# A change to a kernel

A Trainium2 kernel in raw Bass. Each change is traced through the code before it is run; then its result is given, and at the end why.

## The inputs

From the reference program:

~~~python
kernel_name = 'mk_seq_preln_d2_jaxref_r8_4d83df'
~~~

The reference program's inputs, by name, type and shape:

~~~text
L0_attn_x: float32 [4, 1024, 128]
L0_attn_W: float32 [128, 256]
L0_ffn_Wr: float32 [128, 8]
L0_ffn_br: float32 [8]
L0_ffn_ln_g: float32 [128]
L0_ffn_ln_b: float32 [128]
L0_ffn_W1: float32 [8, 128, 512]
L0_ffn_b1: float32 [8, 512]
L0_ffn_W2: float32 [8, 512, 128]
L0_ffn_b2: float32 [8, 128]
L1_attn_wq: float32 [128, 128]
L1_attn_wk: float32 [128, 128]
L1_attn_wv: float32 [128, 128]
L1_attn_wo: float32 [128, 128]
L1_ffn_router_w: float32 [128, 16]
L1_ffn_router_b: float32 [16]
L1_ffn_w1: float32 [16, 128, 256]
L1_ffn_b1: float32 [16, 256]
L1_ffn_w2: float32 [16, 256, 128]
L1_ffn_b2: float32 [16, 128]
~~~

## The kernel

This version passes the check below. Parts that the changes do not touch are left out, as marked.

~~~python
from contextlib import ExitStack
import concourse.bass as bass
from concourse import mybir
ALU = mybir.AluOpType
ACT = mybir.ActivationFunctionType
F32 = mybir.dt.float32
F16 = mybir.dt.float16
BF16 = mybir.dt.bfloat16
U32 = mybir.dt.uint32
AX_X = mybir.AxisListType.X
ds = bass.ds
P = 128
EPS = 1e-5
WS = 8.0
PBIAS = 6.931471805599453
def build(nc, L0_attn_x, L0_attn_W, L0_ffn_Wr, L0_ffn_br, L0_ffn_ln_g, L0_ffn_ln_b, L0_ffn_W1, L0_ffn_b1,
          L0_ffn_W2, L0_ffn_b2, L1_attn_wq, L1_attn_wk, L1_attn_wv, L1_attn_wo, L1_ffn_router_w,
          L1_ffn_router_b, L1_ffn_w1, L1_ffn_b1, L1_ffn_w2, L1_ffn_b2, out):
    B, S, D = L0_attn_x.shape
    NT = B * S // P
    TB = 4
    N = TB * P
    NB = NT // TB
    JT = S // P
    E0, _, F0 = L0_ffn_W1.shape
    E1, _, F1 = L1_ffn_w1.shape
    SCORE = 1.0 / float((D / 16) ** 0.5)
    assert D == P and NB == 2 * B and JT == 2 * TB and E0 * F0 == E1 * F1 and E0 == JT
    G = 2
    GT = NT // G
    GB = GT // TB
    QG = -(-(GT + E0 - 1) // TB)
    ST = QG * TB
    QUADS = G * QG
    NI0 = F0 // P
    NI1 = F1 // P
    LAG = 2
# ... lines 38 to 42 left out
    with ExitStack() as ctx:
# ... lines 44 to 47 left out
        ps = ctx.enter_context(nc.psum_tensor("ps", [P, 8, N], F32))
        x = sb("x", [P, NT, D])
        xT_hi = sb("xT_hi", [P, NT * P], F16)
        xT_lo = sb("xT_lo", [P, NT * P], F16)
# ... lines 52 to 56 left out
        W_raw = sb("W_raw", [P, 2 * D])
        W_hi = sb("W_hi", [P, 2 * D], F16)
        W_lo = sb("W_lo", [P, 2 * D], F16)
# ... lines 60 to 68 left out
        EF = E0 * F0
        W2_AT = LAG * NI1
        w1_hi = sb("w1_hi", [P, EF], F16)
        w1_lo = sb("w1_lo", [P, EF], F16)
        w2_parts = sb("w2_parts", [P, W2_AT + EF // P, 2, P], F16)
        w2_hi, w2_lo = w2_parts[:, :, 0], w2_parts[:, :, 1]
        stage_a = sb("stage_a", [P, EF])
# ... lines 76 to 80 left out
        mv = sb("mv", [P, NT, 2])
# ... lines 82 to 86 left out
        rs = sb("rs", [P, NT])
        rs2 = sb("rs2", [P, NT])
        nmr = sb("nmr", [P, NT])
        ve = sb("ve", [P, NT])
# ... lines 91 to 128 left out
        xT32 = sb("xT32", [P, 2, N])
# ... lines 130 to 164 left out
        raw_w2 = stage_b[:].rearrange("p (k n) -> p k n", n=P)
# ... lines 166 to 179 left out
        in_x = [sem(f"in_x{b}") for b in range(B)]
# ... lines 181 to 188 left out
        n1 = sem("n1")
        n2 = sem("n2")
        a_t = sem("a_t")
        a_hi = sem("a_hi")
        a_lo = sem("a_lo")
# ... lines 194 to 202 left out
        scattered = [sem(f"scattered{g}") for g in range(G)]
        gath = [sem(f"gath{b}") for b in range(B)]
# ... lines 205 to 214 left out
        s2_mm = sem("s2_mm")
# ... lines 216 to 229 left out
        W_split = sem("W_split")
        W_hi_done = sem("W_hi_done")
        mv_ready = sem("mv_ready")
# ... lines 233 to 235 left out
        mv_copied = sem("mv_copied")
        sqrt_done = sem("sqrt_done")
        normed = sem("normed")
        transposed = sem("transposed")
        hi_made = sem("hi_made")
        t32_made = sem("t32_made")
        lo_made = sem("lo_made")
# ... lines 243 to 249 left out
        routed_mm = sem("routed_mm")
# ... lines 251 to 257 left out
        ew_hi = sem("ew_hi")
        ew_lo = sem("ew_lo")
        ew_scaled = sem("ew_scaled")
# ... lines 261 to 293 left out
        x3_done = sem("x3_done")
# ... lines 295 to 302 left out
        def turn_bank(i, k):
            return i if k == 0 else i % 4
# ... lines 305 to 308 left out
        def after(engine, semaphore, count):
            if not (isinstance(count, int) and count <= 0):
                engine.wait_ge(semaphore, count)
# ... lines 312 to 314 left out
        def _(sp):
            for b in range(B):
                sp.dma_start(x[:, JT * b:JT * (b + 1), :], x_in[b]).then_inc(in_x[b], 16)
                if b == 0:
                    sp.dma_start(W_raw[:], L0_attn_W).then_inc(in_W, 16)
# ... lines 320 to 332 left out
            sp.dma_start(stage_a[:].rearrange("p (e f) -> p e f", e=E0), L0_ffn_W1.rearrange("e d f -> d e f")).then_inc(in_w1, 16)
# ... lines 334 to 341 left out
            for q in range(QUADS + 2):
                if q < QUADS:
# ... lines 344 to 348 left out
                    sp.dma_start(xs_t[:, q % 2], xs_dram[g][k * N:(k + 1) * N, :].rearrange("(t p) d -> p t d", p=P)).then_inc(in_xs[q % 2], 16)
                if q == 1:
                    sp.wait_ge(ew_lo, E0)
                    sp.dma_start(stage_a[:].rearrange("p (e f) -> p e f", e=E1), L1_ffn_w1.rearrange("e d f -> d e f")).then_inc(in_w1, 16)
# ... lines 353 to 359 left out
            sp.wait_ge(yadd, B)
            for b in range(B):
                sp.dma_start(x2_nat[b], x[:, JT * b:JT * (b + 1), :]).then_inc(x2_out, 16)
            sp.wait_ge(x2_out, 16 * B)
            sp.wait_ge(ew_lo, E0 + 3)
            for b in range(B):
                sp.dma_start(stage_a[:, b * S:(b + 1) * S], x2_per[b]).then_inc(x2_in, 16)
            for i in range(NB):
                sp.wait_ge(acc_done, (i + 1) * E1)
# ... lines 369 to 372 left out
        def _(pool):
# ... lines 374 to 378 left out
            nc.gpsimd.iota(iota_i[:], [[1, E1]], channel_multiplier=0).then_inc(pool_zero, 1)
# ... lines 380 to 403 left out
            pool.wait_ge(zinit, 16 * G * (ST // JT))
            for g in range(G):
# ... lines 406 to 409 left out
            for g in range(G):
# ... lines 411 to 415 left out
            pool.wait_ge(ew_hi, E0 + 3)
            nc.gpsimd.tensor_tensor(w1_lo[:].rearrange("d (e c p) -> d e c p", e=E1, c=NI1),
                                    stage_a[:].rearrange("d (e p c) -> d e c p", e=E1, c=NI1),
                                    w1_hi[:].rearrange("d (e c p) -> d e c p", e=E1, c=NI1), ALU.subtract).then_inc(ew_lo, 1)
            nc.gpsimd.tensor_tensor(w2_lo[:, W2_AT:], raw_w2, w2_hi[:, W2_AT:], ALU.subtract).then_inc(ew_lo, 1)
            nc.gpsimd.tensor_tensor(w2_lo[:, 0:W2_AT], raw_w2[:, EF // P - W2_AT:], w2_hi[:, 0:W2_AT],
                                    ALU.subtract).then_inc(ew_lo, 1)
            def probabilities(b):
                for v in range(1, 2 * JT, 2):
                    pool.wait_ge(p_hi_odd, b * JT + v // 2 + 1)
                    nc.gpsimd.tensor_tensor(pr_lo[:, v // JT, v % JT, :], prob32[v % 4], pr_hi[:, v // JT, v % JT, :],
                                            ALU.subtract).then_inc(p_lo_odd, 1)
            probabilities(0)
            with pool.Fori(1, B) as b:
                probabilities(b)
            def low_parts(f):
                for q in range(QS):
# ... lines 433 to 436 left out
                    nc.gpsimd.tensor_tensor(h_lo[:, q, 1, :], h32[:, (q % 2) * 2 + 1, :], h_hi[:, q, 1, :],
                                            ALU.subtract).then_inc(hlo_odd, 1)
# ... lines 439 to 442 left out
        def _(act):
            act.wait_ge(pool_const, POOL_CONSTS)
            act.wait_ge(in_W, 16)
            nc.scalar.mul(W_hi[:], W_raw[:], WS).then_inc(W_hi_done, 1)
            def deviations(variance, cols):
                nc.scalar.activation(sd[:, cols], variance, ACT.Sqrt, bias=eps_c[:]).then_inc(sqrt_done, 1)
            def normals(i, n):
                act.wait_ge(scale_ready, n)
                for t in range(TB):
                    tile = i * TB + t
                    ins = nc.scalar.activation(xh[:, i % 2, t, :], x[:, tile, :], ACT.Identity, bias=nmr[:, tile:tile + 1],
# ... lines 454 to 461 stand in the diff
                    h = j % 2
                    act.wait_ge(hg_done, j + 1)
                    after(act, scanned, j - 1)
                    hidden, gates_in = ps[:, 4 + 2 * h, :], ps[:, 5 + 2 * h, :]
                    nc.scalar.activation(wA[:, h, :], gates_in, ACT.Sigmoid, scale=-1.0 / WS)
                    nc.scalar.activation(wB[:, h, :], gates_in, ACT.Sigmoid, scale=1.0 / WS)
                    nc.scalar.activation(wC[:, h, :], hidden, ACT.Sigmoid, scale=1.0 / WS)
                    nc.scalar.activation(wD[:, h, :], hidden, ACT.Identity, scale=1.0 / WS, bias=half[:]).then_inc(gates, 1)
                j = i + 3
                if 0 <= j < NB:
# ... lines 472 to 480 stand in the diff
            deviations(ve[:], everything)
            for i in range(NB):
                act.wait_ge(p_t, i + 1)
                after(act, rt_mm, i - 1)
                nc.scalar.copy(xT32[:, i % 2, :], ps[:, i % 2, :]).then_inc(p_t32, 1)
                if i == 0:
                    act.wait_ge(in_w1, 16)
                    act.wait_ge(in_w2, 16)
                e = slice(i * F0, (i + 1) * F0)
                nc.scalar.mul(w1_hi[:, e].rearrange("d (c p) -> d c p", c=NI0), stage_a[:, e].rearrange("d (p c) -> d c p", c=NI0), WS)
                nc.scalar.mul(w2_hi[:, W2_AT + i * NI0:W2_AT + (i + 1) * NI0], raw_w2[:, i * NI0:(i + 1) * NI0],
                              WS).then_inc(ew_hi, 1)
# ... lines 493 to 497 left out
            def features(q, par):
                act.wait_ge(xs_tr, q + 1)
                after(act, xglo_done, q - 1)
                nc.scalar.activation(xg[:, par, :], ps[:, par, :], ACT.Identity, scale=ln_g[:], bias=ln_b[:]).then_inc(xg_done, 1)
                act.wait_ge(xg_done, q + 1)
                after(act, s1_mm, (q - 1) * TB)
                nc.scalar.copy(xg_hi[:, par], xg[:, par, :]).then_inc(xghi_done, 1)
            def quad(q, par, next_features=True):
                for t in range(TB):
# ... lines 507 to 509 left out
                    after(act, s2_mm, q * TB + t - TB + 1)
                    nc.scalar.activation(s_hi[:, t].rearrange("p c n -> p (c n)"), ps[:, 2 + t, :],
                                         ACT.Relu).then_inc(shi_done, 1)
            def scaled_weights(k):
                for weights, loaded in ((stage_a, in_w1), (stage_b, in_w2)):
                    act.wait_ge(loaded, 32)
                    nc.scalar.mul(weights[:, ds(k * N, N)], weights[:, ds(k * N, N)], WS).then_inc(ew_scaled, 1)
            act.wait_ge(in_rows, 64)
            nc.scalar.mul(b1_rowsv, b1_rawv, WS).then_inc(rows_hi, 1)
            nc.scalar.mul(b2_rows[:], b2_raw, WS * WS).then_inc(rows_hi, 1)
# ... lines 520 to 526 left out
            quad(QUADS - 2, 0)
            quad(QUADS - 1, 1, next_features=False)
            def experts():
                def steps(f):
                    for q in range(QS):
                        s = f * QS + q
                        for ic in range(NI1):
                            slot = (q % 2) * 2 + ic
                            act.wait_ge(g1_done, s * NI1 + ic + 1)
                            if not (isinstance(f, int) and s < 2):
                                act.wait_ge((hlo_done, hlo_odd)[ic], s - 1)
                            e = (f % (E1 // QS)) * QS + q
                            nc.scalar.activation(h32[:, slot, :], ps[:, slot, :], ACT.Gelu, scale=1.0 / WS,
                                                 bias=b1[:, ds(e, 1), ic]).then_inc(act_done, 1)
                        act.wait_ge(act_done, s * NI1 + 1)
                        if not (isinstance(f, int) and s < QS):
                            act.wait_ge(g2_done, s - QS + 1)
                        nc.scalar.copy(h_hi[:, q, 0, :], h32[:, (q % 2) * 2, :]).then_inc(hhi_done, 1)
                steps(0)
                with act.Fori(1, STEPS // QS) as f:
# ... lines 547 to 575 stand in the diff
                    hc = m % 2
                    if m == 0:
                        after(act, st_mm, b * 2 * JT)
                    nc.scalar.mul((q_hi if m < 2 else k_hi)[:, hc * N:(hc + 1) * N], ps[:, qk_bank(m), :],
                                  SCORE / WS if m < 2 else 1.0 / WS).then_inc(qk_hi, 1)
            def normalised(b):
                after(act, o_lo_done, b)
                for qt in range(JT):
                    act.wait_ge(o_rcp, b * JT + qt + 1)
                    nc.scalar.activation(o32[:, qt, :], ps[:, 6 + qt % 2, 0:D], ACT.Identity,
                                         scale=osum[:, qt:qt + 1]).then_inc(o_norm, 1)
                act.wait_ge(o_norm, b * JT + JT)
                after(act, wo_mm, b)
                nc.scalar.copy(o_hi, o32[:]).then_inc(o_hi_done, 1)
            def probabilities(b):
                for u in range(2 * JT + 1):
                    if u < 2 * JT:
                        act.wait_ge(st_mm, b * 2 * JT + u + 1)
                        after(act, (p_lo_even, p_lo_odd)[u % 2], b * JT + u // 2 - 1)
                        nc.scalar.activation(prob32[u % 4], ps[:, u % 4, :], ACT.Exp, bias=pbias_c[:]).then_inc(p_exp, 1)
                    if u % 2 == 1:
                        v = u - 1
                        act.wait_ge(p_exp, b * 2 * JT + v + 1)
                        if v == 0:
                            after(act, pv_mm, b * JT)
                        nc.scalar.copy(pr_hi[:, v // JT, v % JT, :], prob32[v % 4]).then_inc(p_hi_even, 1)
                    if u in (5, 7):
                        hc = (u - 5) // 2
                        act.wait_ge(vp_mm, b * 2 + hc + 1)
                        nc.scalar.mul(v_hi[:, hc * TB:(hc + 1) * TB, 0:D], ps[:, 4 + hc, :].rearrange("p (t d) -> p t d", t=TB),
                                      1.0 / WS).then_inc(vp_hi, 1)
            group_features(0)
            queries_keys(0)
            group_features(1)
            act.wait_ge(ew_lo, E0 + 3)
            probabilities(0)
            with act.Fori(1, B) as b:
# ... lines 613 to 622 stand in the diff
                    after(act, b2_mm, i - 1)
                    nc.scalar.copy(cT[0:E1, i % 2, :], ps[0:E1, 6 + i % 2, :]).then_inc(cT_cp, 1)
            for g in range(G):
                act.wait_ge(shifted1, g + 1)
                nc.scalar.activation(ex, exm, ACT.Exp).then_inc(exp_done, 1)
                if g > 0:
                    transposed_weights(g - 1)
            transposed_weights(G - 1)
            experts()
        @block.vector
        def _(dve):
# ... lines 634 to 636 left out
            def split_experts(first, last):
                for e in range(first, last):
                    sl, slots = slice(e * F0, (e + 1) * F0), slice(W2_AT + e * NI0, W2_AT + (e + 1) * NI0)
                    dve.wait_ge(ew_hi, e + 1)
                    STT(out=w1_lo[:, sl].rearrange("d (c p) -> d c p", c=NI0),
                        in0=stage_a[:, sl].rearrange("d (p c) -> d c p", c=NI0), scalar=WS,
                        in1=w1_hi[:, sl].rearrange("d (c p) -> d c p", c=NI0), op0=ALU.mult, op1=ALU.subtract)
                    STT(out=w2_lo[:, slots], in0=raw_w2[:, e * NI0:(e + 1) * NI0], scalar=WS, in1=w2_hi[:, slots], op0=ALU.mult,
                        op1=ALU.subtract).then_inc(ew_lo, 1)
# ... lines 646 to 650 left out
            TT, TS, STT = nc.vector.tensor_tensor, nc.vector.tensor_scalar, nc.vector.scalar_tensor_tensor
            def token_statistics(b):
# ... lines 653 to 655 left out
                for t in range(JT):
                    ins = nc.vector.bn_aggr(mv[:, b * JT + t, :], st8[:, t, :])
                counted[0] += 1
                ins.then_inc(mv_ready, 1)
                dve.wait_ge(mv_ready, counted[0])
            def inverse_root(res, variance, cols, n):
                dve.wait_ge(sqrt_done, n)
                link(nc.vector.reciprocal(r0[:, cols], sd[:, cols]))
                link(TT(nt1[:, cols], r0[:, cols], r0[:, cols], ALU.mult))
                link(STT(out=nt2[:, cols], in0=variance, scalar=EPS, in1=nt1[:, cols], op0=ALU.add, op1=ALU.mult))
                link(TS(nt3[:, cols], nt2[:, cols], -0.5, 1.5, ALU.mult, ALU.add))
                link(TT(res[:, cols], r0[:, cols], nt3[:, cols], ALU.mult))
            def shift(cols):
                STT(out=nmr[:, cols], in0=mv[:, cols, 0], scalar=-1.0, in1=rs[:, cols], op0=ALU.mult,
                    op1=ALU.mult).then_inc(scale_ready, 1)
# ... lines 671 to 685 stand in the diff
                    link(TT(wC[:, h, :], wC[:, h, :], wD[:, h, :], ALU.max))
                    link(TT(wB[:, h, :], wB[:, h, :], wC[:, h, :], ALU.mult))
                    after(dve, back_t, i - 1)
# ... lines 689 to 699 stand in the diff
                    xb = x[:, j * TB:(j + 1) * TB, :].rearrange("p t d -> p (t d)")
                    TT(xb, ps[:, 2 + j % 2, :], xb, ALU.add).then_inc(x_added, 1)
# ... lines 702 to 711 stand in the diff
            for i in range(NB):
                for t in range(i * TB, (i + 1) * TB):
                    ins = normal(xn_tile(t), t, rs)
                ins.then_inc(n2, 1)
            def over(ap, n, like):
                return ap.unsqueeze(2).to_broadcast([P, n, like])
            def route(g):
                tiles = slice(g * GT, (g + 1) * GT)
                dve.wait_ge(rt_mm, GB * (g + 1))
                raw = ps[:, 2 + g, 0:GT * E0].rearrange("p (t e) -> p t e", t=GT)
                link(TT(num0[:], raw, over(unscale[:, tiles], GT, E0), ALU.mult))
                link(TT(lg0[:], num0[:], br[0][:].unsqueeze(1).to_broadcast([P, GT, E0]), ALU.add))
                link(nc.vector.tensor_reduce(top0[:], lg0[:], AX_X, ALU.max))
                TT(exm0[:], lg0[:], over(top0[:], GT, E0), ALU.subtract).then_inc(shifted, 1)
                link(TT(eq0[:], lg0[:], over(top0[:], GT, E0), ALU.is_equal))
                iob = iom[:].unsqueeze(1).to_broadcast([P, GT, E0])
                link(TT(num0[:], eq0[:], iob, ALU.mult))
                link(nc.vector.tensor_reduce(first0[:], num0[:], AX_X, ALU.min))
                TT(oh_bf[:], iob, over(first0[:], GT, E0), ALU.is_equal).then_inc(oh_done, 1)
# ... lines 731 to 734 left out
                link(TS(gate[:, tiles], rden0[:], 1.0 / (WS * WS), None, ALU.mult))
            def sort_positions(g):
# ... lines 737 to 741 left out
                link(nc.vector.tensor_tensor_scan(flat(cum[:]), flat(notfirst[:]), flat(tot[:]), 0.0, ALU.mult, ALU.add))
                link(TT(big[:, :, 0:GT], cum[:, :, GT - 1:GT].to_broadcast([P, E0, GT]),
                        kf[:].unsqueeze(1).to_broadcast([P, E0, GT]), ALU.is_gt))
                link(nc.vector.tensor_reduce(ntile[:], big[:, :, 0:GT], AX_X, ALU.add))
                link(nc.vector.tensor_tensor_scan(ends[:], ones8[:], ntile[:], 0.0, ALU.mult, ALU.add))
                link(TT(starts[:], ends[:], ntile[:], ALU.subtract))
                link(TT(rank[:], cum[:], tot[:], ALU.subtract))
                link(TT(rank[:], before, rank[:], ALU.add))
                link(STT(out=rank[:], in0=starts[:].unsqueeze(2).to_broadcast([P, E0, GT]), scalar=float(P), in1=rank[:],
                         op0=ALU.mult, op1=ALU.add))
                link(TT(cum[:].rearrange("p e t -> p t e"), oh_bf[:], rank[:].rearrange("p e t -> p t e"), ALU.mult))
                link(nc.vector.tensor_reduce(posf[:], cum[:].rearrange("p e t -> p t e"), AX_X, ALU.add))
                nc.vector.tensor_copy(pos[:, g * GT:(g + 1) * GT], posf[:]).then_inc(pos_done, 1)
                link(TT(big[:].rearrange("p e j -> p j e"), ends[:].unsqueeze(1).to_broadcast([P, ST, E0]),
                        jf[:].unsqueeze(2).to_broadcast([P, ST, E0]), ALU.is_le))
                tiles = slice(g * ST, (g + 1) * ST)
                link(nc.vector.tensor_reduce(texf[:, tiles], big[:].rearrange("p e j -> p j e"), AX_X, ALU.add))
                link(TS(texf[:, tiles], texf[:, tiles], float(E0 - 1), None, ALU.min))
                nc.vector.tensor_copy(tex[:, tiles], texf[:, tiles]).then_inc(tex_done, 1)
            dve.wait_ge(in_small, 16 * 8)
            dve.wait_ge(pool_const, POOL_CONSTS)
            link(TS(iom[:], iota_e[:, 0:E0], float(E0), None, ALU.subtract))
            link(TS(erow[ROW_LO:ROW_LO + E0, :], erow[ROW_LO:ROW_LO + E0, :], float(ROW_LO), None, ALU.subtract))
            split_experts(0, 3)
            for g in range(G):
# ... lines 767 to 772 left out
            low = slice(ROW_LO, ROW_LO + E0)
            STT(out=b1_rowsv[low], in0=b1_rawv[low], scalar=WS, in1=b1_rowsv[low], op0=ALU.mult,
                op1=ALU.subtract).then_inc(rows_lo, 1)
            STT(out=b2_rows[low], in0=b2_raw[low], scalar=WS * WS, in1=b2_rows[low], op0=ALU.mult,
                op1=ALU.subtract).then_inc(rows_lo, 1)
            def features(q, par):
                dve.wait_ge(xghi_done, q + 1)
                TT(xg_lo[:, par], xg[:, par, :], xg_hi[:, par], ALU.subtract).then_inc(xglo_done, 1)
                after(dve, s2_mm, (q - 1) * TB)
                TS(selq[:, par].rearrange("p (t n) -> p t n", t=TB), over(texf[:, ds(q * TB, TB)], TB, P), erow[:], None,
                   ALU.is_equal).then_inc(sel_done, 1)
            def output(q, par, pair):
                dve.wait_ge(s2_mm, q * TB + 2 * pair + 2)
                if pair == 0:
                    after(dve, y_st[par], 16 * (q // 2) if isinstance(q, int) else (q - par) * 8)
# ... lines 788 to 791 left out
                TT(low, y[:, :, 0], low, ALU.add).then_inc(y_cp, 1)
            def quad(q, par, next_features=True):
                for t in range(TB):
# ... lines 795 to 799 left out
                    STT(out=s_lo[:, t].rearrange("p c n -> p (c n)"), in0=ps[:, 2 + t, :], scalar=0.0,
                        in1=s_hi[:, t].rearrange("p c n -> p (c n)"), op0=ALU.max, op1=ALU.subtract).then_inc(slo_done, 1)
            dve.wait_ge(tex_done, G)
# ... lines 803 to 808 left out
            quad(QUADS - 2, 0)
            quad(QUADS - 1, 1, next_features=False)
            for pair in range(2):
                output(QUADS - 1, 1, pair)
            def low_features(first, last, k):
                for i in range(first, last):
                    dve.wait_ge(hi_made, k * NB + i + 1)
                    cols = slice(i * N, (i + 1) * N)
                    TT(xT_lo[:, cols], ps[:, turn_bank(i, k), :], xT_hi[:, cols], ALU.subtract).then_inc(lo_made, 1)
            for g in range(G):
                for b in range(g * B // G, (g + 1) * B // G):
                    dve.wait_ge(gath[b], 16 * JT)
                    for t in range(b * JT, (b + 1) * JT):
                        ins = STT(out=x[:, t, :], in0=yg[:, t, :], scalar=gate[:, t:t + 1], in1=x[:, t, :], op0=ALU.mult, op1=ALU.add)
                    ins.then_inc(yadd, 1)
                    dve.wait_ge(yadd, b + 1)
                    token_statistics(b)
                    if b == B - 2:
                        low_features(0, GB, 0)
                        dve.wait_ge(pw_hi_done, 1)
# ... lines 829 to 835 stand in the diff
                    dve.wait_ge(g2_done, s + 1)
                    if not (isinstance(s, int) and s == 0):
                        dve.wait_ge(acc_done, s)
                    for t in range(TB):
                        tile = (s // E1) * TB + t
                        xt = x[:, ds(tile, 1), :].rearrange("p a d -> p (a d)")
                        ins = nc.vector.scalar_tensor_tensor(out=xt, in0=ps[:, 4 + q, t * P:(t + 1) * P],
                                                             scalar=comb[:, ds(s * TB + t, 1)], in1=xt,
                                                             op0=ALU.mult, op1=ALU.add)
                    ins.then_inc(acc_done, 1)
                def steps(f):
                    for q in range(QS):
                        s = f * QS + q
                        dve.wait_ge(act_done, s * NI1 + 2)
# ... lines 850 to 853 left out
                        nc.vector.tensor_tensor(h_lo[:, q, 0, :], h32[:, (q % 2) * 2, :], h_hi[:, q, 0, :],
                                                ALU.subtract).then_inc(hlo_done, 1)
# ... lines 856 to 864 left out
            def queries_keys(b):
                for m in range(4):
                    dve.wait_ge(qk_hi, b * 4 + m + 1)
                    cols = slice((m % 2) * N, (m % 2 + 1) * N)
                    hi, lo = (q_hi, q_lo) if m < 2 else (k_hi, k_lo)
                    STT(out=lo[:, cols], in0=ps[:, qk_bank(m), :], scalar=SCORE / WS if m < 2 else 1.0 / WS, in1=hi[:, cols],
                        op0=ALU.mult, op1=ALU.subtract).then_inc(qk_lo, 1)
            def maxima(b, scores=True, values=True):
                if scores:
                    after(dve, st_mm, b * 2 * JT)
                if values:
                    after(dve, o_norm, (b - 1) * JT)
                for qt in range(JT):
                    if scores:
                        dve.wait_ge(sn_mm, b * JT + qt + 1)
                        pair = 2 * (qt % 2)
                        nc.vector.tensor_reduce(nmax[:, qt:qt + 1], ps[:, pair:pair + 2, :].rearrange("p a n -> p (a n)"),
                                                AX_X, ALU.max).then_inc(max_done, 1)
                    if values:
                        dve.wait_ge(pv_mm, (b - 1) * JT + qt + 1)
                        nc.vector.reciprocal(osum[:, qt:qt + 1], ps[:, 6 + qt % 2, D:D + 1]).then_inc(o_rcp, 1)
                    if scores:
                        dve.wait_ge(max_done, b * JT + qt + 1)
                        TS(dg[:, qt, :], ident[:], nmax[:, qt:qt + 1], -1.0, ALU.mult, ALU.mult).then_inc(diag_done, 1)
                if values:
                    dve.wait_ge(o_hi_done, b)
                    TT(o_lo, o32[:], o_hi, ALU.subtract).then_inc(o_lo_done, 1)
            def residual(b):
                dve.wait_ge(wo_mm, b + 1)
                STT(out=x[:, ds(b * JT, JT), :].rearrange("p j d -> p (j d)"), in0=ps[:, 6:8, :].rearrange("p a n -> p (a n)"),
                    scalar=1.0 / WS, in1=stage_a[:, ds(b * S, S)], op0=ALU.mult, op1=ALU.add).then_inc(x3_done, 1)
            def batch_statistics(b, tiles):
                if tiles.start == 0:
                    wait_alone(x3_done, b + 1)
                for t in range(JT)[tiles]:
                    ins = nc.vector.bn_stats(st8[:, t, :], x[:, ds(b * JT + t, 1), :].rearrange("p a d -> p (a d)"))
                if tiles.stop == JT:
                    ins.then_inc(stats, 1)
                    dve.wait_ge(mv_copied, b)
# ... lines 904 to 908 left out
                    nc.vector.tensor_copy(mv[:, ds(b * JT, JT), :], agg8[:]).then_inc(mv_copied, 1)
            def probabilities(b, previous=True):
                after(dve, pv_mm, b * JT)
                for v in range(0, 2 * JT, 2):
# ... lines 913 to 915 left out
                    TT(pr_lo[:, v // JT, v % JT, :], prob32[v % 4], pr_hi[:, v // JT, v % JT, :],
                       ALU.subtract).then_inc(p_lo_even, 1)
                    if v == 4 and previous:
                        residual(b - 1)
                    if v in (6, 8):
                        hc = (v - 6) // 2
                        dve.wait_ge(vp_hi, b * 2 + hc + 1)
                        tiles = slice(hc * TB, (hc + 1) * TB)
                        STT(out=v_lo[:, tiles, 0:D], in0=ps[:, 4 + hc, :].rearrange("p (t d) -> p t d", t=TB), scalar=1.0 / WS,
                            in1=v_hi[:, tiles, 0:D], op0=ALU.mult, op1=ALU.subtract).then_inc(vp_lo, 1)
                    if 6 <= v <= 12 and previous:
                        batch_statistics(b - 1, slice(v - 6, v - 4))
            queries_keys(0)
            maxima(0, values=False)
            low_features(GB, NB, 0)
            dve.wait_ge(ew_lo, E0 + 3)
            probabilities(0, previous=False)
            dve.wait_ge(x2_in, 16 * B)
            with dve.Fori(1, B) as b:
# ... lines 935 to 946 stand in the diff
                link(TT(lg, raw, br[1][:].unsqueeze(1).to_broadcast([P, GT, E1]), ALU.add))
                for t in range(GT):
                    ins = nc.vector.max(top[:, t, :], lg[:, t, :])
                link(ins)
                for t in range(GT):
                    ins = nc.vector.max_index(idx[:, t, :], top[:, t, :], lg[:, t, :])
                link(ins)
                TT(exm, lg, over(top[:, :, 0], GT, E1), ALU.subtract).then_inc(shifted1, 1)
                link(nc.vector.tensor_copy(idf[:], idx[:]))
                iob = iota_e[:].unsqueeze(1).to_broadcast([P, GT, E1])
                for k in range(4):
                    ins = TT(eqk[:, k], iob, over(idf[:, :, k], GT, E1), ALU.is_equal)
                link(ins)
                link(TT(eqk[:, 0:2], eqk[:, 0:2], eqk[:, 2:4], ALU.add))
                link(TT(eqk[:, 0], eqk[:, 0], eqk[:, 1], ALU.add))
                dve.wait_ge(exp_done, g + 1)
                link(TT(num, ex, eqk[:, 0], ALU.mult))
                link(nc.vector.tensor_reduce(den[:], num, AX_X, ALU.add))
                link(nc.vector.reciprocal(rden[:], den[:]))
                link(TT(cw[:, g], num, over(rden[:], GT, E1), ALU.mult))
                link(nc.vector.tensor_copy(cw_parts[:, g, 0], cw[:, g]))
                TT(cw_parts[:, g, 1], cw[:, g], cw_parts[:, g, 0], ALU.subtract).then_inc(c_ready, 1)
                for k in range(GB):
                    i = g * GB + k
                    cv = comb[:, i * E1 * TB:(i + 1) * E1 * TB].rearrange("p (e t) -> p t e", t=TB)
                    ins = TS(cv, cw[:, g, k * TB:(k + 1) * TB, :], 1.0 / WS, None, ALU.mult)
                link(ins)
            for g in range(G):
                low_features(g * GB, (g + 1) * GB, 1)
                route_top(g)
            for i in range(NB):
                dve.wait_ge(b2_mm, i + 1)
                xb = x[:, i * TB:(i + 1) * TB, :].rearrange("p t d -> p (t d)")
                TT(xb, ps[:, b2_bank(i), :], xb, ALU.add).then_inc(b2_added, 1)
# ... lines 981 to 983 left out
        def _(pe):
            mm = nc.tensor.matmul
            def product(out, a, b, last=True):
                mm(out, a[0], b[0], start=True, stop=False)
                mm(out, a[0], b[1], start=False, stop=False)
                return mm(out, a[1], b[0], start=False, stop=last)
# ... lines 990 to 994 left out
            pe.wait_ge(W_split, 1)
            for i in range(-3, NB):
                if i >= 0:
                    pe.wait_ge(scanned, i + 1)
                    after(pe, x_added, i - 1)
                    turn([hT[:, i % 2, t * P:(t + 1) * P] for t in range(TB)], 2 + i % 2, back_t)
                j = i + 2
                if 0 <= j < NB:
                    pe.wait_ge(a_lo, j + 1)
                    after(pe, gates, j - 1)
                    xi = (xT_hi[:, j * N:(j + 1) * N], xT_lo[:, j * N:(j + 1) * N])
                    bank = 4 + 2 * (j % 2)
                    product(ps[:, bank, :], (W_hi[:, 0:D], W_lo[:, 0:D]), xi)
                    product(ps[:, bank + 1, :], (W_hi[:, D:2 * D], W_lo[:, D:2 * D]), xi).then_inc(hg_done, 1)
                j = i + 3
                if j < NB:
                    pe.wait_ge(n1, j + 1)
# ... lines 1012 to 1036 left out
            def turned(q, par):
# ... lines 1038 to 1056 left out
            def output(q, t, par, expert):
# ... lines 1058 to 1068 left out
                ins.then_inc(s2_mm, 1)
# ... lines 1070 to 1083 left out
            pe.wait_ge(tex_done, G)
# ... lines 1085 to 1095 left out
            def turned_block(i, k):
                pe.wait_ge(normed, k * NB + i + 1)
                if i in (4, 5) and k == 0:
                    pe.wait_ge(qk_lo, i - 3)
                elif i >= 4 and k == 1:
                    pe.wait_ge(lo_made, NB + i - 3)
                turn([xh[:, i % 2, t, :] for t in range(TB)], turn_bank(i, k), transposed)
            def experts():
                def first(f, q):
                    s = f * QS + q
                    blk = f // (E1 // QS)
                    e = (f % (E1 // QS)) * QS + q
                    xi = (xT_hi[:, ds(blk * N, N)], xT_lo[:, ds(blk * N, N)])
                    for ic in range(NI1):
                        if not (isinstance(f, int) and s < 2):
                            pe.wait_ge(act_done, s * NI1 + ic - 3)
                        w = ds((e * NI1 + ic) * P, P)
                        product(ps[:, (q % 2) * 2 + ic, :], (w1_hi[:, w], w1_lo[:, w]), xi).then_inc(g1_done, 1)
                def second(f, q):
                    s = f * QS + q - LAG
                    e = (f % (E1 // QS)) * QS + q
# ... lines 1117 to 1123 left out
                    for t in range(TB):
                        tok = slice(t * P, (t + 1) * P)
                        o = ps[:, 4 + q % 2, tok]
                        for ic in range(NI1):
                            both = w2_parts[:, ds(e * NI1 + ic, 1)].rearrange("p a h n -> p (a h n)")
                            mm(o, h_hi[:, buf, ic, tok], both[:, 0:P], start=ic == 0, stop=False)
                            mm(o, h_hi[:, buf, ic, tok], both[:, P:2 * P], start=False, stop=False)
                            ins = mm(o, h_lo[:, buf, ic, tok], both[:, 0:P], start=False, stop=ic == NI1 - 1)
                    ins.then_inc(g2_done, 1)
                pe.wait_ge(b2_added, GB)
                for q in range(QS):
                    first(0, q)
                    if q >= LAG:
                        second(0, q)
                with pe.Fori(1, STEPS // QS) as f:
                    for q in range(QS):
                        first(f, q)
# ... lines 1141 to 1144 left out
            pe.wait_ge(y_cp, QUADS * 2)
# ... lines 1146 to 1148 left out
            for i in range(GB):
                turned_block(i, 0)
            pe.wait_ge(pw_lo_done, 1)
            pe.wait_ge(lo_made, GB)
            def queries_keys(b):
                for m in range(4):
                    if m < 2:
                        after(pe, vp_lo, b * 2)
                    else:
                        after(pe, p_exp, b * 2 * JT)
# ... lines 1159 to 1165 stand in the diff
                if values:
                    pe.wait_ge(p_lo_even, b * JT)
                    pe.wait_ge(p_lo_odd, b * JT)
                    pe.wait_ge(vp_lo, b * 2)
                    after(pe, x3_done, b - 1)
                for qt in range(JT):
                    if scores:
                        if qt == 1:
                            pe.wait_ge(qk_lo, b * 4 + 4)
                        if qt >= 2:
                            pe.wait_ge(max_done, b * JT + qt - 1)
                        for h in range(2):
# ... lines 1178 to 1185 stand in the diff
                            pe.wait_ge(o_norm, (b - 1) * JT + qt - 1)
                        o = ps[:, 6 + qt % 2, 0:VC]
                        for kt in range(JT):
                            ph, pl = pr_hi[:, qh, kt, t * P:(t + 1) * P], pr_lo[:, qh, kt, t * P:(t + 1) * P]
                            mm(o, ph, v_hi[:, kt, :], start=kt == 0, stop=False)
# ... lines 1191 to 1196 stand in the diff
                    ins = product(ps[:, 6 + j // TB, (j % TB) * P:(j % TB + 1) * P], (o_hi[:, j, :], o_lo[:, j, :]),
                                  (pw_hi[:, 3, :], pw_lo[:, 3, :]))
                ins.then_inc(wo_mm, 1)
            def shifted_scores(b, previous=True):
                pe.wait_ge(diag_done, b * JT + JT)
                pe.wait_ge(qk_lo, b * 4 + 4)
                for u in range(2 * JT):
# ... lines 1204 to 1207 left out
                    kk, qq = slice(kt * P, (kt + 1) * P), slice(qh * N, (qh + 1) * N)
                    product(o, (k_hi[:, kk], k_lo[:, kk]), (q_hi[:, qq], q_lo[:, qq]), last=False)
# ... lines 1210 to 1213 left out
                    if u in (3, 5):
                        hc = (u - 3) // 2
                        if not previous:
                            pe.wait_ge(lo_made, NB)
                        for t in range(TB):
                            cols = ds(b * S + (hc * TB + t) * P, P)
                            ins = product(ps[:, 4 + hc, t * P:(t + 1) * P], (xT_hi[:, cols], xT_lo[:, cols]),
# ... lines 1221 to 1238 stand in the diff
                    pe.wait_ge(t32_made, j + 1)
                    for t in range(TB):
                        k = (j % GB) * TB + t
# ... lines 1242 to 1248 stand in the diff
                    pe.wait_ge(c_ready, g + 1)
                    after(pe, cT_cp, i - 1)
                    for t in range(TB):
                        for part in range(2):
                            ins = mm(ps[0:E1, 6 + i % 2, t * P:(t + 1) * P], cw_parts[:, g, part, (i % GB) * TB + t, :],
                                     ident16[:], start=part == 0, stop=part == 1)
# ... lines 1255 to 1260 stand in the diff
                    for t in range(TB):
                        ins = mm(ps[:, b2_bank(j), t * P:(t + 1) * P], cT[0:E1, j % 2, t * P:(t + 1) * P], b2[:], start=True, stop=True)
                    ins.then_inc(b2_mm, 1)
            pe.wait_ge(ew_lo, E0 + 3)
            experts()
_INS = ["L0_attn_x", "L0_attn_W", "L0_ffn_Wr", "L0_ffn_br", "L0_ffn_ln_g", "L0_ffn_ln_b", "L0_ffn_W1", "L0_ffn_b1",
        "L0_ffn_W2", "L0_ffn_b2", "L1_attn_wq", "L1_attn_wk", "L1_attn_wv", "L1_attn_wo", "L1_ffn_router_w",
# ... lines 1268 to 1286 left out
~~~

## The check

Each version is built for the chip and then run in the instruction-level simulator with its race detector on. The run must end, and the outputs must be finite and agree with the reference within bounds. A version can fail by a data race, a semaphore race, a deadlock, NaN or inf, wrong values, a read of memory that it has not written, or a refusal by the build. The simulator fills memory that was never written with NaN and refuses most reads of bytes that still belong to an earlier tile. The race detector takes semaphore waits and drains, with what follows from them, as order. Queue order serves between TensorE's matmuls and transposes, except in the row-tile case below; on another engine it does not order a compute instruction's write after an earlier compute instruction's read, whatever the distance. It also counts as data races, when nothing orders them, two engines on one PSUM bank and 32-partition quadrant, reads included; two matmuls from different row tiles of one tiling mode into one bank and quadrant; and two Pool instructions in which different Q7 cores both read or both write the same 16 partitions, the cores being counted from each operand's start partition. A wait on an engine's compute instruction covers its earlier compute instructions. Most reads of SBUF or PSUM bytes last written under another tensor's name are refused, padding included.

## Change 1, to the kernel above

~~~diff
--- before.py
+++ after.py
@@ -454,8 +454,8 @@
                                                scale=rs[:, tile:tile + 1])
                 return ins
             everything = slice(0, NT)
-            act.wait_ge(mv_ready, B)
-            deviations(mv[:, :, 1], everything)
+            act.wait_ge(mv_ready, 1)
+            deviations(mv[:, 0:JT, 1], slice(0, JT))
             for i in range(-4, NB):
                 j = i + 1
                 if 0 <= j < NB:
@@ -472,9 +472,12 @@
                     act.wait_ge(a_t, j + 1)
                     nc.scalar.copy(xT_hi[:, j * N:(j + 1) * N], ps[:, j % 2, :]).then_inc(a_hi, 1)
                 j = i + 4
+                if j == 2:
+                    act.wait_ge(mv_ready, B)
+                    deviations(mv[:, JT:, 1], slice(JT, NT))
                 if j < NB:
                     after(act, a_t, j - 1)
-                    normals(j, 1).then_inc(n1, 1)
+                    normals(j, 1 if j < 2 else 2).then_inc(n1, 1)
             act.wait_ge(mv_ready, 2 * B)
             deviations(mv[:, :, 1], everything)
             act.wait_ge(ve_ready, 1)
@@ -547,29 +550,20 @@
                     steps(f)
             act.wait_ge(pw_t, 1)
             nc.scalar.mul(pw_hi[:].rearrange("p n d -> p (n d)"), ps[:, 7, :], WS).then_inc(pw_hi_done, 1)
-            def features_of(first, last, k, n):
+            def features_of(first, last, n):
                 for i in range(first, last + 1):
                     if i < last:
-                        after(act, transposed, k * NB + i - 1 if i >= 2 else 0)
+                        after(act, transposed, i - 1 if i >= 2 else 0)
                         normals(i, n).then_inc(normed, 1)
                     j = i - 1
                     if j >= first:
-                        act.wait_ge(transposed, k * NB + j + 1)
-                        if k == 1:
-                            after(act, routed_mm, j - 1)
-                            nc.scalar.copy(xT32[:, j % 2, :], ps[:, turn_bank(j, k), :]).then_inc(t32_made, 1)
-                        nc.scalar.copy(xT_hi[:, j * N:(j + 1) * N], ps[:, turn_bank(j, k), :]).then_inc(hi_made, 1)
-            act.wait_ge(s2_mm, QUADS * TB)
-            act.wait_ge(ew_scaled, 2 * EF // N)
-            nc.scalar.copy(w1_hi[:].rearrange("d (e c p) -> d e c p", e=E1, c=NI1),
-                           stage_a[:].rearrange("d (e p c) -> d e c p", e=E1, c=NI1)).then_inc(ew_hi, 1)
-            nc.scalar.copy(w2_hi[:, W2_AT:], raw_w2).then_inc(ew_hi, 1)
-            nc.scalar.copy(w2_hi[:, 0:W2_AT], raw_w2[:, EF // P - W2_AT:]).then_inc(ew_hi, 1)
+                        act.wait_ge(transposed, j + 1)
+                        nc.scalar.copy(xT_hi[:, j * N:(j + 1) * N], ps[:, turn_bank(j, 0), :]).then_inc(hi_made, 1)
             def group_features(g):
                 tiles = slice(g * GT, (g + 1) * GT)
                 act.wait_ge(mv_ready, 2 * B + (g + 1) * (B // G))
                 deviations(mv[:, tiles, 1], tiles)
-                features_of(g * GB, (g + 1) * GB, 0, g + 2)
+                features_of(g * GB, (g + 1) * GB, g + 3)
             def queries_keys(b):
                 for m in range(4):
                     act.wait_ge(qk_mm, b * 4 + m + 1)
@@ -613,10 +607,21 @@
                 queries_keys(b)
                 normalised(b - 1)
                 probabilities(b)
+            act.wait_ge(mv_copied, B - 1)
+            deviations(mv[:, 0:NT - JT, 1], slice(0, NT - JT))
+            for i in range(2):
+                normals(i, 5).then_inc(normed, 1)
             normalised(B - 1)
-            act.wait_ge(mv_copied, B)
-            deviations(mv[:, :, 1], everything)
-            features_of(0, NB, 1, 4)
+            for i in range(NB):
+                act.wait_ge(transposed, NB + i + 1)
+                after(act, routed_mm, i - 1)
+                nc.scalar.copy(xT32[:, i % 2, :], ps[:, turn_bank(i, 1), :]).then_inc(t32_made, 1)
+                nc.scalar.copy(xT_hi[:, i * N:(i + 1) * N], ps[:, turn_bank(i, 1), :]).then_inc(hi_made, 1)
+                if i == 2:
+                    act.wait_ge(mv_copied, B)
+                    deviations(mv[:, NT - JT:, 1], slice(NT - JT, NT))
+                if i + 2 < NB:
+                    normals(i + 2, 5 if i + 2 < NB - 2 else 6).then_inc(normed, 1)
             def transposed_weights(g):
                 for i in range(g * GB, (g + 1) * GB):
                     act.wait_ge(cT_mm, i + 1)
@@ -671,15 +676,23 @@
             everything = slice(0, NT)
             def normal(dst, t, scale):
                 return TS(dst, x[:, t, :], mv[:, t, 0:1], scale[:, t:t + 1], ALU.subtract, ALU.mult)
+            def low_block(j):
+                cols = slice(j * N, (j + 1) * N)
+                dve.wait_ge(a_hi, j + 1)
+                TT(xT_lo[:, cols], ps[:, j % 2, :], xT_hi[:, cols], ALU.subtract).then_inc(a_lo, 1)
             for b in range(B):
                 dve.wait_ge(in_x[b], 16)
                 token_statistics(b)
-            dve.wait_ge(W_hi_done, 1)
-            nc.vector.scalar_tensor_tensor(out=W_lo[:], in0=W_raw[:], scalar=WS, in1=W_hi[:], op0=ALU.mult,
-                                           op1=ALU.subtract).then_inc(W_split, 1)
-            inverse_root(rs, mv[:, :, 1], everything, 1)
-            shift(everything)
-            for i in range(-2, NB + 1):
+                if b == 0:
+                    inverse_root(rs, mv[:, 0:JT, 1], slice(0, JT), 1)
+                    shift(slice(0, JT))
+                    dve.wait_ge(W_hi_done, 1)
+                    STT(out=W_lo[:], in0=W_raw[:], scalar=WS, in1=W_hi[:], op0=ALU.mult, op1=ALU.subtract).then_inc(W_split, 1)
+                elif b < 3:
+                    low_block(b - 1)
+            inverse_root(rs, mv[:, JT:, 1], slice(JT, NT), 2)
+            shift(slice(JT, NT))
+            for i in range(0, NB + 1):
                 if 0 <= i < NB:
                     h = i % 2
                     dve.wait_ge(gates, i + 1)
@@ -689,11 +702,8 @@
                     nc.vector.tensor_tensor_scan(hT[:, h, :], wA[:, h, :], wB[:, h, :], 0.0 if h == 0 else hT[:, 0, N - 1:N],
                                                  ALU.mult, ALU.add).then_inc(scanned, 1)
                     dve.wait_ge(scanned, i + 1)
-                j = i + 2
-                if 0 <= j < NB:
-                    cols = slice(j * N, (j + 1) * N)
-                    dve.wait_ge(a_hi, j + 1)
-                    TT(xT_lo[:, cols], ps[:, j % 2, :], xT_hi[:, cols], ALU.subtract).then_inc(a_lo, 1)
+                if i + 2 < NB:
+                    low_block(i + 2)
                 j = i - 1
                 if j >= 0:
                     dve.wait_ge(back_t, j + 1)
@@ -702,10 +712,10 @@
                     dve.wait_ge(x_added, j + 1)
                     if j % 2 == 1:
                         token_statistics(j // 2)
-            inverse_root(rs, mv[:, :, 1], everything, 2)
+            inverse_root(rs, mv[:, :, 1], everything, 3)
             link(TT(nt1[:], rs[:], rs[:], ALU.mult))
             TT(ve[:], mv[:, :, 1], nt1[:], ALU.mult).then_inc(ve_ready, 1)
-            inverse_root(rs2, ve[:], everything, 3)
+            inverse_root(rs2, ve[:], everything, 4)
             link(STT(out=unscale[:], in0=ve[:], scalar=EPS, in1=rs2[:], op0=ALU.add, op1=ALU.mult))
             link(TT(rs[:], rs[:], rs2[:], ALU.mult))
             dve.wait_ge(a_t, NB)
@@ -829,7 +839,7 @@
                         STT(out=pw_lo[:].rearrange("p n d -> p (n d)"), in0=ps[:, 7, :], scalar=WS,
                             in1=pw_hi[:].rearrange("p n d -> p (n d)"), op0=ALU.mult, op1=ALU.subtract).then_inc(pw_lo_done, 1)
                 tiles = slice(g * GT, (g + 1) * GT)
-                inverse_root(rs, mv[:, tiles, 1], tiles, g + 4)
+                inverse_root(rs, mv[:, tiles, 1], tiles, g + 5)
                 shift(tiles)
             def experts():
                 def accumulate(s, q):
@@ -935,12 +945,15 @@
                 queries_keys(b)
                 maxima(b)
                 probabilities(b)
+            dve.wait_ge(mv_copied, B - 1)
+            inverse_root(rs, mv[:, 0:NT - JT, 1], slice(0, NT - JT), G + 5)
+            shift(slice(0, NT - JT))
             maxima(B, scores=False)
             residual(B - 1)
             batch_statistics(B - 1, slice(0, JT))
             dve.wait_ge(mv_copied, B)
-            inverse_root(rs, mv[:, :, 1], everything, G + 4)
-            shift(everything)
+            inverse_root(rs, mv[:, NT - JT:, 1], slice(NT - JT, NT), G + 6)
+            shift(slice(NT - JT, NT))
             def route_top(g):
                 dve.wait_ge(routed_mm, GB * (g + 1))
                 raw = ps[:, 4 + g, 0:GT * E1].rearrange("p (t e) -> p t e", t=GT)
@@ -1159,7 +1172,7 @@
                     cols, w = ds(b * S + (m % 2) * N, N), m // 2
                     product(ps[:, qk_bank(m), :], (pw_hi[:, w, :], pw_lo[:, w, :]),
                             (xT_hi[:, cols], xT_lo[:, cols])).then_inc(qk_mm, 1)
-            def scores_and_values(b, scores=True, values=True, turned=()):
+            def scores_and_values(b, scores=True, values=True, turned={}, k=0):
                 if scores:
                     pe.wait_ge(qk_hi, b * 4 + 4)
                     after(pe, p_exp, b * 2 * JT)
@@ -1178,8 +1191,6 @@
                             ins = mm(ps[:, 2 * (qt % 2) + h, :], q_hi[:, qt * P:(qt + 1) * P], k_hi[:, h * N:(h + 1) * N],
                                      start=True, stop=True)
                         ins.then_inc(sn_mm, 1)
-                        if qt % 2 == 1 and qt // 2 < len(turned):
-                            turned_block(turned[qt // 2], 0)
                     if values:
                         qh, t = qt // TB, qt % TB
                         if qt >= 2:
@@ -1191,6 +1202,8 @@
                             mm(o, ph, v_lo[:, kt, :], start=False, stop=False)
                             ins = mm(o, pl, v_hi[:, kt, :], start=False, stop=kt == JT - 1)
                         ins.then_inc(pv_mm, 1)
+                    if qt in turned:
+                        turned_block(turned[qt], k)
             def projected(b):
                 pe.wait_ge(o_lo_done, b + 1)
                 for j in range(JT):
@@ -1221,18 +1234,17 @@
                                           (pw_hi[:, 2, :], pw_lo[:, 2, :]))
                         ins.then_inc(vp_mm, 1)
             queries_keys(0)
-            scores_and_values(0, values=False, turned=range(GB, NB))
+            scores_and_values(0, values=False, turned={1: 4, 3: 5, 5: 6, 7: 7})
             shifted_scores(0, previous=False)
             pe.wait_ge(lo_made, NB)
             with pe.Fori(1, B) as b:
                 queries_keys(b)
                 scores_and_values(b)
                 shifted_scores(b)
-            scores_and_values(B, scores=False)
+            scores_and_values(B, scores=False, turned={5: 0, 7: 1}, k=1)
             projected(B - 1)
-            pe.wait_ge(x3_done, B)
-            for i in range(NB + 1):
-                if i < NB:
+            for i in range(1, NB + 1):
+                if 2 <= i < NB:
                     turned_block(i, 1)
                 j = i - 1
                 if j >= 0:
@@ -1242,7 +1254,7 @@
                         ins = mm(ps[:, 4 + j // GB, k * E1:(k + 1) * E1], xT32[:, j % 2, t * P:(t + 1) * P], Wr[1][:],
                                  start=True, stop=True)
                     ins.then_inc(routed_mm, 1)
-            pe.wait_ge(lo_made, 2 * NB)
+            pe.wait_ge(x3_done, B)
             for i in range(NB + 1):
                 if i < NB:
                     g = i // GB
@@ -1255,6 +1267,8 @@
                     ins.then_inc(cT_mm, 1)
                 j = i - 1
                 if j >= 0:
+                    if j == 0:
+                        pe.wait_ge(lo_made, 2 * NB)
                     pe.wait_ge(cT_cp, j + 1)
                     if j >= GB + 2:
                         pe.wait_ge(b2_added, j - 1)
~~~

### Trace

1. Hunks in order.
- ACT start: square root split into tiles 0..JT (after `mv_ready` 1) and JT..NT (after `mv_ready` B, at j == 2); touches `sd`, `sqrt_done`, `scale_ready`, `n1`.
- ACT `features_of`: loses its `k` argument. The lines from `act.wait_ge(s2_mm, QUADS * TB)` to the third `.then_inc(ew_hi, 1)` go away (`w1_hi`, `w2_hi`, `ew_hi`). `group_features` now asks for g + 3.
- ACT after the batch loop: square root split at NT-JT; `xh`, `xT32`, `xT_hi`, `normed`, `t32_made`, `hi_made`.
- DVE start: `low_block`, first inverse root inside b == 0, `W_lo`, `a_lo`; the scan loop starts at 0.
- DVE renumbered `sqrt_done` counts: 3, 4, g + 5, G + 5, G + 6.
- DVE end: root for all but the last batch comes before `maxima(B, scores=False)`.
- PE: `turned` becomes a dict with `k`; two `turned_block(.., 1)` calls move into the value pass; the `x3_done` and `lo_made` waits move.

2. Sizes. The old `turned=range(GB, NB)` becomes `{1: 4, 3: 5, 5: 6, 7: 7}`, so GB = 4 and NB = 8. `NB == 2 * B` gives B = 4; E0 == JT == 2 * TB = 8; NT = 32.

3. ACT start. Can the new order stall? ACT waits `mv_ready` 1, writes `sd[0:8]`, and `sqrt_done` becomes 1. DVE at b = 0 has set `mv_ready` 1, waits `sqrt_done` 1, and `shift` sets `scale_ready` 1. `W_hi_done` is ACT's first compute instruction. At i = -4, `normals(0, 1)` runs; at i = -3, `a_hi` 1, then `normals(1, 1)`; at i = -2, `a_hi` 2, then `mv_ready` 4 is awaited. DVE at b = 1 needs `a_hi` 1 and at b = 2 needs `a_hi` 2, both issued before ACT's wait. DVE then finishes b = 3, `mv_ready` is 4, and ACT gives `sqrt_done` 2. No cycle there.

4. Do those pieces collide in memory? ACT reads `mv[:, 0:8, 1]`, DVE writes `mv` tiles from 8 up: disjoint. `sd`, `r0` and `nmr` are sliced by the same columns. `low_block(j)` reads bank j % 2 after `a_hi` j + 1, so ACT's copy of that bank is over; the printed counts of `a_lo` come in the same order 0, 1, 2, ... as before. The scan loop from i = 0 emits blocks 2..7; with blocks 0 and 1 that makes 8. Some PE waits here are left out.

5. Do the counts of `sqrt_done` and `scale_ready` agree? ACT's square roots: 1, 2 (start), 3 (`mv`), 4 (`ve`), 5 and 6 (groups), 7 and 8 (end). DVE asks for 1, 2, 3, 4, g + 5 = 5, 6, then G + 5 = 7 and G + 6 = 8. `shift` calls: two at the start, two for groups, two at the end; ACT asks 1, 2, then 3, 4, then 5, 6. All match.

6. The removed copies. Who now raises `ew_hi`, and who waits on it? The printed increments left are in the loop `for i in range(NB)`, one after each `nc.scalar.mul(w2_hi[:, W2_AT + i * NI0:...], WS).then_inc(ew_hi, 1)`, which gives 8 = E0. DVE's `split_experts` waits `ew_hi` e + 1, at most 8, so it passes. Pool executes `pool.wait_ge(ew_hi, E0 + 3)`, which is 11. In the kernel before, the three copies took it from 8 to 11: `w1_hi` from `stage_a`, `w2_hi[:, W2_AT:]` and `w2_hi[:, 0:W2_AT]`.

7. Are the copies placed elsewhere by the diff? The hunk goes from 29 lines to 20. Its minus lines number 14 and its plus lines 5, so it is complete, and the plus lines hold no `ew_hi`. The other ACT hunks add only `deviations`, `normals`, the `xT32` and `xT_hi` copies and waits. No added line in the DVE or PE hunks writes `w1_hi` or `w2_hi` either.

8. Could a left-out, unchanged line supply the three counts? In the passing kernel Pool's wait for 11 guards reads of `w1_hi` and `w2_hi` written by the three copies. With extra increments that land before the last copy, 11 would be reached before it and that guard would be open. The loop plus the copies is exactly 8 + 3, so `ew_hi` likely stays at 8.

9. Consequence. Pool stops at `ew_hi` 11. After that wait it would issue the three `ALU.subtract` instructions with `.then_inc(ew_lo, 1)`. DVE's `split_experts` gives one `ew_lo` per expert, 8 in all, so `ew_lo` stays at E0 = 8. These waits need E0 + 3 = 11: `sp.wait_ge(ew_lo, E0 + 3)`, ACT's before `probabilities(0)`, DVE's after `low_features(GB, NB, 0)`, and PE's before `experts()`. SP therefore never loads `x2_in`; ACT gives no `p_exp`, so PE, which needs ACT's progress in the scores and the batch loop, stops as well. Pool's own wait has no possible setter left.

10. Does something fail earlier than the hang? The removed block also held ACT's waits on `s2_mm` QUADS * TB and `ew_scaled`. What follows on ACT is `deviations` behind `mv_ready` 2B + 2, and DVE raises that only after `gath[b]`. The next writes are `sd`, `xh` and `xT_hi`; the `a_t` transposes of `xh` and the `xT_hi` products were over long before, as DVE's `scanned` and `a_t` NB waits show. No printed reader of those buffers is left unordered.

11. The remaining places come after the hang. `turned_block(0, 1)` at qt = 5 and `turned_block(1, 1)` at qt = 7 of the value pass write banks 0 and 1, which the value pass (banks 6 and 7) does not use. ACT issues `normals(0)` and `normals(1)` before `normalised(B - 1)`, so PE's wait on `normed` at qt = 5 would be met. These cannot matter while Pool is stopped.

12. Weighing. The early split and the counts hold. The lost increments are certain on every schedule: Pool wants 11 of `ew_hi` and 8 is all that arrives, after which SP, ACT, DVE and PE wait on `ew_lo` 11. The run is expected to stop without ending, before the weights of the second layer could be read stale.

Verdict before the run: it deadlocks (chance of passing: 3 in 100).

### Result

The version deadlocked.

~~~text
DeadlockException: Deadlock detected!
simulate(): machine quiescent with 51 timeline(s) still parked — deadlock:
  core 0 I-141: parked on SemWait { wait: SyncWait { sync_type: semaphore, id: 188, ant_name: Some("ew_lo"), wait_mode: sem_ge_imm, wait_value: Some(11), wait_reg: None }, receive_overhead_ns: 0 }
  core 0 I-2330: parked on SemWait { wait: SyncWait { sync_type: semaphore, id: 188, ant_name: Some("ew_lo"), wait_mode: sem_ge_imm, wait_value: Some(11), wait_reg: None }, receive_overhead_ns: 11 }
  core 0 I-393: parked on SemWait { wait: SyncWait { sync_type: semaphore, id: 187, ant_name: Some("ew_hi"), wait_mode: sem_ge_imm, wait_value: Some(11), wait_reg: None }, receive_overhead_ns: 35 }
[cut]
~~~

## Trying a fix

Steps 6 to 9 found it: I-393, parked on `ew_hi` 11, is Pool's `E0 + 3` wait, and I-141 and I-2330, parked on `ew_lo` 11, follow from it; the list is cut. The three copies must return, and their two guards return with them.

~~~diff
--- before.py
+++ after.py
@@ -560,4 +560,10 @@
                         act.wait_ge(transposed, j + 1)
                         nc.scalar.copy(xT_hi[:, j * N:(j + 1) * N], ps[:, turn_bank(j, 0), :]).then_inc(hi_made, 1)
+            act.wait_ge(s2_mm, QUADS * TB)
+            act.wait_ge(ew_scaled, 2 * EF // N)
+            nc.scalar.copy(w1_hi[:].rearrange("d (e c p) -> d e c p", e=E1, c=NI1),
+                           stage_a[:].rearrange("d (e p c) -> d e c p", e=E1, c=NI1)).then_inc(ew_hi, 1)
+            nc.scalar.copy(w2_hi[:, W2_AT:], raw_w2).then_inc(ew_hi, 1)
+            nc.scalar.copy(w2_hi[:, 0:W2_AT], raw_w2[:, EF // P - W2_AT:]).then_inc(ew_hi, 1)
             def group_features(g):
                 tiles = slice(g * GT, (g + 1) * GT)
~~~

The copies raise `ew_hi` from 8 to 11, so Pool can issue its three subtractions and `ew_lo` reaches 11 for SP, ACT, DVE and PE. Both guards return at the place that passed before, ahead of `group_features(0)`. The risk is a second fault that the hang hid: the two `turned_block` calls in the value pass, or the moved `x3_done` and `lo_made` waits. Their printed counts and banks agree, so passing is likely. Chance of passing: 87 in 100.

The patched version passed the check.

The run confirms that restoring both guards and all three copies lets the version end with correct values; it was not run on a chip. The patch cures the fault, since the copies also write `w1_hi` and `w2_hi`, and takes back only the removal of those lines. A later place on ACT, before `act.wait_ge(ew_lo, E0 + 3)`, would also supply the counts (untried). The other hunks passed together; none was tested alone.

## Why change 1 failed

The deciding rule comes from the code's own counts: a wait for at least a count needs increments that add up to it, from instructions that still exist. Before the change the three copies supplied the last three, and their two waits kept them behind the first layer's use of the weights (`s2_mm`) and behind the scaling of the second layer's (`ew_scaled`). A chip would hang too: the Trainium skill's page on debugging hangs names unsatisfiable semaphore waits as a cause of kernel hangs.

The trace in hindsight. The forecast before the first run was right; steps 6 and 7 decided it. Step 12 is false in one point: PE does not reach its own wait on `ew_lo`, which stands at the end before `experts()`. As step 9 says, PE stops earlier, at the latest in the batch loop's `queries_keys(b)` for b = 1, where `after(pe, vp_lo, b * 2)` needs the `probabilities(0)` that DVE never starts. Step 8 inferred what left-out lines could hold, and step 9's total of 8 for `ew_lo` rests partly on `split_experts` calls that are not printed; the parked waits show that neither semaphore reached its target. Step 3 left some PE waits unseen. The patched version keeps the rest of the change, so the early split of the square root and the moved `turned_block` calls, which steps 3 to 5 and 11 cleared, pass the check together.

To carry over. When a change deletes instructions, recount every semaphore those instructions raised against each remaining wait, and check which buffers they alone wrote.
